# A change to a kernel

A Trainium2 kernel in raw Bass. Each change is traced through the code before it is run; then its result is given, and at the end why.

## The inputs

From the reference program:

~~~python
kernel_name = 'mk_decoder_postln_d1_seqx_r8_27dd03'
~~~

The reference program's inputs, by name, type and shape:

~~~text
x: float32 [16, 128, 256]
fside_S2_0: float32 [128]
ctx_2048: float32 [16, 128, 256]
L0_attn_w_qkv: float32 [256, 6144]
L0_attn_w_gates: float32 [256, 16]
L0_attn_w_out: float32 [2048, 256]
L0_xattn_k: float32 [16, 256]
L0_ffn_wg_router: float32 [32, 256]
L0_ffn_w_gate: float32 [32, 256, 176]
L0_ffn_w_up: float32 [32, 256, 176]
L0_ffn_w_down: float32 [32, 176, 256]
L0_ffn_ws_gate: float32 [256, 352]
L0_ffn_ws_up: float32 [256, 352]
L0_ffn_ws_down: float32 [352, 256]
~~~

## The kernel

This version passes the check below. Parts that the changes do not touch are left out, as marked.

~~~python
from contextlib import ExitStack
import concourse.bass as bass
from concourse import mybir
F32 = mybir.dt.float32
F32R = mybir.dt.float32r
U32 = mybir.dt.uint32
I32 = mybir.dt.int32
ALU = mybir.AluOpType
ACT = mybir.ActivationFunctionType
AX = mybir.AxisListType
P = 128
LN_EPS = 1e-5
GB = 4
class Scope:
    def __init__(self, nc, ctx, prefix):
        self.nc, self.ctx, self.prefix = nc, ctx, prefix
    def sb(self, name, shape, dt=F32):
        return self.ctx.enter_context(self.nc.sbuf_tensor(self.prefix + name, shape, dt))
    def ps(self, name, shape, dt=F32):
        return self.ctx.enter_context(self.nc.psum_tensor(self.prefix + name, shape, dt))
    def sem(self, name):
        return self.ctx.enter_context(self.nc.semaphore(self.prefix + name))
# ... lines 23 to 26 left out
def layer_norm(dve, x, out, stats, agg, std, rstd, steps, std_ready, n_before, tick):
    count = x.shape[1]
    for n in range(count):
        last = dve.bn_stats(stats[:, n, :], x[:, n, :])
# ... lines 31 to 33 left out
        last = dve.bn_aggr(agg[:, n, :], stats[:, n, :])
# ... lines 35 to 38 left out
    for n in range(count):
        last = dve.tensor_scalar(out[:, n, :], x[:, n, :], agg[:, n, 0:1], rstd[:, n:n + 1],
                                 ALU.subtract, ALU.mult)
# ... lines 42 to 48 left out
def attention_stage(nc, ident, eps, x, w_qkv, w_gates, w_out, x1, fills, copies):
    B, N, D = x.shape
    H = w_gates.shape[1]
    DH = w_qkv.shape[1] // (3 * H)
    G = B // GB
    KB = D // P
# ... lines 55 to 61 left out
    NCH = w_qkv.shape[1] // CH
# ... lines 63 to 65 left out
    assert (N, DH, T, HG * DH, H // HG, WOH * D, KB * CH) == (P, P, 512, 512, GB, 1024, 1024)
# ... lines 67 to 71 left out
    with ExitStack() as ctx:
        s = Scope(nc, ctx, "at_")
        w_hi, w_lo = s.sb("w_hi", [P, KB, 3 * H * DH], F32R), s.sb("w_lo", [P, KB, 3 * H * DH], F32R)
        wo_hi, wo_lo = s.sb("wo_hi", [P, H, D], F32R), s.sb("wo_lo", [P, H, D], F32R)
# ... lines 76 to 90 left out
        x_for_T = s.sb("x_for_T", [P, GB, D])
        x_res, x_out = (raw[:, n, :].rearrange("p (b c) -> p b c", b=GB) for n in range(2))
        ps_qv, ps_k, ps_s, ps_oT = (s.ps(n, [P, T]) for n in ("ps_qv", "ps_k", "ps_s", "ps_oT"))
        ps_o, ps_acc = s.ps("ps_o", [P, GB, D]), s.ps("ps_acc", [P, GB, D])
# ... lines 95 to 97 left out
        gates_loaded, hi_split, lo_split, ones_ready, causal_ready = (
            s.sem(n) for n in ("gates_loaded", "hi_split", "lo_split", "ones_ready", "causal_ready"))
# ... lines 100 to 126 left out
        def for_groups(eng, group):
            group(0, True, False)
            with eng.Fori(1, G - 1) as g:
                group(g, False, False)
            group(G - 1, False, True)
        block = ctx.enter_context(nc.Block())
        @block.sync
        def _(sp):
            sp.dma_start(x_for_T[:], x_in[:, 0:GB, :]).then_inc(x_for_T_loaded, 16)
            sp.dma_start(wg_raw[:], wg_in).then_inc(gates_loaded, 16)
            for n, (src, _, _, k) in enumerate(chunks):
                if n >= NRAW:
                    sp.wait_ge(hi_split, n - NRAW + 2)
                    sp.wait_ge(lo_split, n - NRAW + 2)
                sp.dma_start(raw_chunk(n, k), src).then_inc(raw_loaded[n % NRAW], 16)
            sp.wait_ge(hi_split, len(chunks) + 1)
            sp.wait_ge(lo_split, len(chunks) + 1)
            for dst, src in copies:
                sp.dma_start(dst, src).then_inc(filled, 16)
            FR = 12
            def fill(g):
                for dst, row in fills:
                    width = dst.shape[1]
                    share = dst.shape[0] // G
                    for n in range(share // (P * FR)):
                        sp.dma_start(dst[bass.ds(g * share + n * P * FR, P * FR), :]
                                     .rearrange("(p r) w -> p r w", p=P),
                                     row[:].unsqueeze(1).broadcast_to([P, FR, width])).then_inc(filled, 16)
            def group(g, first, last):
                if not first:
                    sp.wait_ge(sum_ready, g)
                sp.dma_start(x_res, x_in[:, bass.ds(g * GB, GB), :]).then_inc(x_res_loaded, 16)
                if not last:
                    sp.wait_ge(xT_in_psum, g + 1)
                    sp.dma_start(x_for_T[:], x_in[:, bass.ds(g * GB + GB, GB), :]).then_inc(x_for_T_loaded, 16)
# ... lines 162 to 164 left out
            def store(g):
                sp.wait_ge(x1_ready, g + 1)
                sp.dma_start(x1_out[:, bass.ds(g * GB, GB), :], x_out).then_inc(x1_stored, 16)
# ... lines 168 to 170 left out
            sp.wait_ge(filled, 16 * (len(copies) + sum(dst.shape[0] // (P * FR) for dst, _ in fills)))
        @block.tensor
        def _(pe):
            pe.wait_ge(ones_ready, 1)
            def wait_for_chunks(count):
                pe.wait_ge(hi_split, count + 1)
                pe.wait_ge(lo_split, count + 1)
# ... lines 178 to 189 left out
            def transposes(g):
                pe.wait_ge(x_for_T_loaded, g * 16 + 16)
                for k in range(KB):
                    for b in range(GB):
                        last = pe.transpose(ps_xT[k][:, b * N:(b + 1) * N], x_for_T[:, b, k * P:(k + 1) * P], ident)
# ... lines 195 to 209 left out
            def group(g, first_group, last_group):
                made = EARLY
                for h in range(H + 2):
# ... lines 213 to 224 left out
                    if h >= 2:
# ... lines 226 to 228 left out
                        for b in range(GB):
                            last = pe.transpose(ps_oT[:, b * N:(b + 1) * N], o_norm[:, b, :], ident)
# ... lines 231 to 284 left out
        def _(act):
            def split_chunk(n):
                _, hi, _, k = chunks[n]
                act.wait_ge(raw_loaded[n % NRAW], 16 * (n // NRAW + 1))
                act.activation(hi, raw_chunk(n, k), ACT.Copy).then_inc(hi_split, 1)
# ... lines 290 to 292 left out
            def split_xT(g):
                act.wait_ge(xT_in_psum, g + 1)
                for k in range(KB):
                    last = act.activation(xT_hi[:, k, :], ps_xT[k][:], ACT.Copy)
# ... lines 297 to 302 left out
            def group(g, first_group, last_group):
                for h in range(H + 2):
                    if h == H and not last_group:
                        split_xT(g + 1)
                    if h < H:
                        act.wait_ge(q_in_psum, g * H + h + 1)
                        act.activation(qT[:], ps_qv[:], ACT.Copy).then_inc(q_ready, 1)
                    if h >= 2:
                        act.wait_ge(oT_in_psum, g * H + h - 1)
                        act.activation(oT_hi[:], ps_oT[:], ACT.Copy).then_inc(oT_hi_ready, 1)
# ... lines 313 to 332 left out
            act.activation(wg_hi[:], wg_raw[:], ACT.Copy).then_inc(hi_split, 1)
# ... lines 334 to 338 left out
        def _(pool):
            pool.wait_ge(ones_ready, 2)
            pool.affine_select(out=causal[:], in_=causal[:], compare_op=ALU.is_ge, fill=0.0, base=0,
# ... lines 342 to 350 left out
        def _(dve):
            dve.memset(v[:, :, :, :, DH:VW], 1.0).then_inc(ones_ready, 1)
            dve.memset(causal[:], 1.0).then_inc(ones_ready, 1)
            def split_chunk(n):
                _, hi, lo, k = chunks[n]
                dve.wait_ge(hi_split, n + 2)
                dve.tensor_tensor(lo, raw_chunk(n, k), hi.bitcast(F32), ALU.subtract).then_inc(lo_split, 1)
            def layer_norm_end(g):
# ... lines 359 to 361 left out
                for b in range(GB):
                    last = dve.tensor_scalar(x_out[:, b, :], x_out[:, b, :], agg[:, b, 0:1], rstd[:, b:b + 1],
                                             ALU.subtract, ALU.mult)
# ... lines 365 to 368 left out
            def split_xT(g):
                dve.wait_ge(xT_hi_ready, g + 1)
                for k in range(KB):
                    last = dve.tensor_tensor(xT_lo[:, k, :], ps_xT[k][:], xT_hi[:, k, :].bitcast(F32), ALU.subtract)
# ... lines 373 to 379 left out
            def group(g, first_group, last_group):
                made = EARLY
                for h in range(H + 2):
                    if h == H and not last_group:
                        split_xT(g + 1)
                    if h >= 2:
                        dve.wait_ge(oT_hi_ready, g * H + h - 1)
                        dve.tensor_tensor(oT_lo[:], ps_oT[:], oT_hi[:].bitcast(F32), ALU.subtract)\
# ... lines 388 to 417 left out
                if first_group:
                    dve.wait_ge(lo_split, len(chunks) + 1)
# ... lines 420 to 440 left out
            dve.wait_ge(hi_split, 1)
            dve.tensor_tensor(wg_lo[:], wg_raw[:], wg_hi[:].bitcast(F32), ALU.subtract).then_inc(lo_split, 1)
# ... lines 443 to 449 left out
def convolution_stage(nc, ident, eps, x1, ctx_in, skip_in, padded_kernels, x2):
    B, C, L = x1.shape
    H = padded_kernels.shape[1]
# ... lines 453 to 458 left out
    RESULT, SKIP, ADD_X, ADD_SKIP, ADD_BOTH, STATS, MEANS, RSTD, TRANSPOSES = 3, 4, 2, 4, 9, 7, 8, 10, 9
# ... lines 460 to 463 left out
    toeplitz_src = bass.AP(padded_kernels.tensor, P, [[row - 1, P], [P + L, H], [1, L]])
    with ExitStack() as ctx:
        s = Scope(nc, ctx, "cv_")
# ... lines 467 to 494 left out
        def for_groups(eng, group, end):
            group(0, True, False)
            with eng.Fori(1, G - 1) as g:
# ... lines 498 to 500 left out
        block = ctx.enter_context(nc.Block())
        @block.sync
        def _(sp):
            def load_for_T(g):
                sp.dma_start(x_for_T[:], x1_src[:, bass.ds(g * GB, GB), :]).then_inc(xT_loaded, 16)
                sp.dma_start(c_for_T[:], ctx_src[:, bass.ds(g * GB, GB), :]).then_inc(cT_loaded, 16)
            def load_res(g):
                sp.dma_start(x_res[:].rearrange("p (b l) -> p b l", b=GB), x1_src[:, bass.ds(g * GB, GB), :])\
                  .then_inc(x_res_loaded, 16)
                sp.dma_start(c_res[:].rearrange("p (b l) -> p b l", b=GB), ctx_src[:, bass.ds(g * GB, GB), :])\
# ... lines 511 to 527 left out
        def _(pe):
            def transposes(g):
                for src, loaded, bank, done in ((x_for_T, xT_loaded, ps_v, v_in_psum),
                                                (c_for_T, cT_loaded, ps_c, c_in_psum)):
                    pe.wait_ge(loaded, g * 16 + 16)
                    for lb in range(LB):
                        for b in range(GB):
                            last = pe.transpose(bank[:, (lb * GB + b) * C:(lb * GB + b + 1) * C],
                                                src[:, b, lb * P:(lb + 1) * P], ident)
                    last.then_inc(done, 1)
            def result_end(g):
                pe.wait_ge(vT_ready, g + 1)
                pe.wait_ge(head_out, g * H + H)
                for b in range(GB):
                    for lb in range(LB):
                        last = pe.transpose(ps_v[:, b * L + lb * P:b * L + (lb + 1) * P], outT[:, lb, b, :], ident)
# ... lines 544 to 579 left out
        def _(act):
            def copies(g):
                act.wait_ge(v_in_psum, g + 1)
                act.activation(vT[:, bass.ds(g % 2, 1)].rearrange("p a n c -> p (a n c)"), ps_v[:], ACT.Copy)\
                   .then_inc(vT_ready, 1)
                act.wait_ge(c_in_psum, g + 1)
                act.activation(cT[:, bass.ds(g % 2, 1)].rearrange("p a n c -> p (a n c)"), ps_c[:], ACT.Copy)\
                   .then_inc(cT_ready, 1)
            def end(g):
# ... lines 589 to 591 left out
                for b in range(GB):
                    last = act.activation(x2[:, bass.ds(g * GB + b, 1), :].rearrange("p b l -> p (b l)"), total[:, b, :],
# ... lines 594 to 604 left out
        def _(pool):
# ... lines 606 to 608 left out
            pool.affine_select(out=grid, in_=grid, compare_op=ALU.is_ge, fill=0.0, base=0,
                               pattern=[[-NI, H], [0, NI]], channel_multiplier=1).then_inc(band_steps, 1)
            pool.wait_ge(band_steps, 2)
            pool.affine_select(out=grid, in_=grid, compare_op=ALU.is_ge, fill=0.0, base=NI - 1,
# ... lines 613 to 619 left out
            def group(g, first, last):
# ... lines 621 to 623 left out
                for h in range(H):
# ... lines 625 to 627 left out
                    v_h = vT[:, bass.ds(g % 2, 1), :, ch].rearrange("p a n i -> p (a n) i").unsqueeze(3)
                    c_h = cT[:, bass.ds(g % 2, 1), :, ch].rearrange("p a n i -> p (a n) i").unsqueeze(2)
# ... lines 630 to 642 left out
        def _(dve):
# ... lines 644 to 674 left out
            parts = {ADD_X: add_x, ADD_SKIP: multiply_skip, STATS: statistics, MEANS: means, RSTD: scale_and_shift}
            def end(g):
                for part in parts.values():
                    part(g)
            def group(g, first, last):
                full = [P, NT, NI, NI]
                dve.wait_ge(cT_ready, g + 1)
                for h in range(H + 1):
                    if h < H:
                        ch = slice(h * NI, (h + 1) * NI)
                        c_i = cT[:, bass.ds(g % 2, 1), :, ch].rearrange("p a n i -> p (a n) i").unsqueeze(3)
# ... lines 686 to 698 left out
                    if h in parts and not first:
                        parts[h](g - 1)
            dve.wait_ge(skip_loaded, 16)
            dve.wait_ge(same_head_ready, 1)
            dve.tensor_scalar(skip_sum[:], same_head[:], skip[:], None, ALU.mult).then_inc(skip_sum_ready, 1)
            for_groups(dve, group, end)
TOP_K = 6
# ... lines 706 to 712 stand in the diff
    F = ws_gate.shape[1]
    KB = D // P
    CAP = (queues.shape[0] - BLOCK) // E
    W = D + 2
    T = GB * N
    NCHUNK = B // GB
    NROWS = 4
    FB = [(f, min(P, F - f)) for f in range(0, F, P)]
    assert CAP == CAP_FACTOR * (B * N * TOP_K // E) and CAP == 3 * BLOCK and B * E == 512
    with ExitStack() as ctx:
        s = Scope(nc, ctx, "rt_")
        x2T = s.sb("x2T", [P, KB, B * N])
        router, routerT = s.sb("router", [E, D]), s.sb("routerT", [P, KB, E])
        gate_w, up_w, down_w = s.sb("gate_w", [P, KB, F]), s.sb("up_w", [P, KB, F]), s.sb("down_w", [P, len(FB), D])
# ... lines 727 to 738 left out
        before = s.sb("before", [P, B + 1, E])
# ... lines 740 to 749 left out
        ps_yT, ps_y = s.ps("ps_yT", [P, KB, T]), s.ps("ps_y", [P, 2, D])
# ... lines 751 to 754 left out
        router_loaded, weights_loaded = s.sem("router_loaded"), s.sem("weights_loaded")
# ... lines 756 to 767 left out
            find_at[GB * (c - 1) - 2] = c
        block = ctx.enter_context(nc.Block())
        @block.sync
        def _(sp):
            sp.dma_start(router[:], wg_router).then_inc(router_loaded, 16)
            sp.dma_start(gate_w[:], ws_gate.rearrange("(k p) f -> p k f", p=P)).then_inc(weights_loaded, 16)
# ... lines 774 to 779 stand in the diff
            for k in range(KB):
                last = pe.transpose(ps_router[:, k * E:(k + 1) * E], router[:, k * P:(k + 1) * P], ident[0:E, 0:E])
            last.then_inc(routerT_in_psum, 1)
            def transposes(c):
                if c >= 2:
                    pe.wait_ge(x2T_ready, c - 1)
                for k in range(KB):
                    for b in range(GB):
                        last = pe.transpose(ps_x2T[c % 2][k][:, b * N:(b + 1) * N],
                                            x2_nat[:, c * GB + b, k * P:(k + 1) * P], ident)
# ... lines 790 to 820 left out
            pe.wait_ge(weights_loaded, 16 * (2 + len(FB)))
            def gate_up(n):
# ... lines 823 to 830 left out
            def down(n):
# ... lines 832 to 843 left out
            def back(c, half):
# ... lines 845 to 847 left out
                for b in range(2):
                    for k in range(KB):
                        tok = slice((half * 2 + b) * N, (half * 2 + b + 1) * N)
                        last = pe.transpose(ps_y[:, b, k * P:(k + 1) * P], sharedT[:, k, tok], ident)
                last.then_inc(y_in_psum, 1)
            total = NCHUNK * len(FB)
            gate_up(0)
            gate_up(1)
            for n in range(total):
# ... lines 857 to 860 left out
                down(n)
                if n + 2 < total:
                    gate_up(n + 2)
# ... lines 864 to 867 left out
        def copy_result(act, c):
# ... lines 869 to 871 left out
            act.activation(sharedT[:], ps_yT[:], ACT.Copy).then_inc(yT_ready, 1)
        @block.scalar
        def _(act):
            act.wait_ge(routerT_in_psum, 1)
            act.activation(routerT[:].rearrange("p k e -> p (k e)"), ps_router, ACT.Copy)\
               .then_inc(routerT_ready, 1)
            def copy_x2T(c):
                act.wait_ge(x2T_in_psum, c + 1)
                for k in range(KB):
                    last = act.activation(x2T[:, k, c * T:(c + 1) * T], ps_x2T[c % 2][k][:], ACT.Copy)
# ... lines 882 to 890 left out
            for n in range(NCHUNK * len(FB)):
                c, size = n // len(FB), FB[n % len(FB)][1]
                act.wait_ge(gu_in_psum, n + 1)
                if n >= 2:
                    act.wait_ge(hidden_ready, n - 1)
                act.activation(silu[0:size, n % 2, :], ps_g[n % 2][0:size, :], ACT.Silu).then_inc(silu_ready, 1)
# ... lines 897 to 902 stand in the diff
            pool.wait_ge(iotas, 1)
            pool.affine_select(out=earlier[:], in_=earlier[:], compare_op=ALU.is_gt, fill=0.0, base=0,
                               pattern=[[1, P]], channel_multiplier=-1).then_inc(constants, 1)
            pool.memset(ones[:], 1.0).then_inc(constants, 1)
            pool.iota(expert_no[:], [[1, E]], base=0, channel_multiplier=0,
                      allow_small_or_imprecise_dtypes=True).then_inc(constants, 1)
            pool.iota(queue_start[:], [[CAP, E]], base=0, channel_multiplier=0,
                      allow_small_or_imprecise_dtypes=True).then_inc(constants, 1)
            pool.iota(tags[:, :, :, 1], [[N * TOP_K, B], [1, TOP_K]], base=0, channel_multiplier=TOP_K,
                      allow_small_or_imprecise_dtypes=True).then_inc(constants, 1)
            for b in range(B):
                turn, buf = divmod(b, NROWS)
                pool.wait_ge(rows_ready[buf], turn + 1)
                for k in range(TOP_K):
                    pool.indirect_dma_start(queues, bass.IndirectOffsetOnAxis(ap=rows_i[buf][:, k:k + 1], axis=0),
                                            rows[buf][:, k, :], None, bounds_check=E * CAP - 1,
                                            oob_is_err=False).then_inc(rows_scattered[buf], 16)
            for buf in range(NROWS):
                pool.wait_ge(rows_scattered[buf], 16 * TOP_K * (B // NROWS))
        @block.vector
        def _(dve):
# ... lines 924 to 932 left out
            def choose(c):
# ... lines 934 to 943 left out
                dve.tensor_tensor(shifted[:, seqs], logits[:, seqs], top[:, seqs, 0:1].broadcast_to([P, GB, E]),
                                  ALU.subtract).then_inc(shifted_ready, 1)
                dve.tensor_tensor(top_shifted[:, seqs], top[:, seqs], top[:, seqs, 0:1].broadcast_to([P, GB, 8]),
                                  ALU.subtract).then_inc(shifted_ready, 1)
# ... lines 948 to 966 left out
            def find_places(c):
                seqs = slice(c * GB, (c + 1) * GB)
                dve.wait_ge(places_in_psum, c + 1)
                for b in range(GB):
                    at = c * GB + b
                    step(dve.tensor_tensor(before[:, at + 1, :], before[:, at, :], ps_places[:, 1, b, :], ALU.add))
# ... lines 973 to 982 left out
            def make_plan():
# ... lines 984 to 986 left out
                step(dve.tensor_tensor(pairs_sum[:], pairs_sum[:], pairs[:], ALU.subtract))
# ... lines 988 to 993 left out
                step(dve.tensor_copy(plan, packed[:]))
            def make_rows(b):
                turn, buf = divmod(b, NROWS)
                if turn >= 1:
                    dve.wait_ge(rows_scattered[buf], 16 * TOP_K * turn)
                dve.tensor_copy(rows[buf][:, :, 0:D], x2_nat[:, b, :].unsqueeze(1).broadcast_to([P, TOP_K, D]))
                dve.tensor_copy(rows[buf][:, :, D:W], tags[:, b])
                dve.tensor_copy(rows_i[buf][:], place_i[:, b, :]).then_inc(rows_ready[buf], 1)
            def make_hidden(n):
                size = FB[n % len(FB)][1]
                dve.wait_ge(silu_ready, n + 1)
                dve.tensor_tensor(hidden[0:size, n % 2, :], silu[0:size, n % 2, :], ps_u[n % 2][0:size, :], ALU.mult)\
                   .then_inc(hidden_ready, 1)
            def make_sum(c, half):
# ... lines 1008 to 1013 stand in the diff
            weigh(0)
            find_places(0)
            make_rows(0)
            make_rows(1)
            choose(1)
# ... lines 1019 to 1025 left out
                    weigh(find_at[n])
                    find_places(find_at[n])
                make_hidden(n)
                make_rows(b)
                if n >= len(FB) and n % len(FB) < 2:
                    make_sum(n // len(FB) - 1, n % len(FB))
# ... lines 1032 to 1062 stand in the diff
        hidden_lo = [s.sb(f"hidden_lo{h}", [P, BLOCK], F32R) for h in range(2)]
        tags = [s.sb(f"tags{h}", [P, SUB, 2]) for h in range(2)]
        number = [s.sb(f"number{h}", [P, SUB], U32) for h in range(2)]
        out = [[s.sb(f"out{h}{n}", [P, D]) for n in range(SUB)] for h in range(2)]
        tick = s.sb("tick", [P, 3])
        size = (FT, P)
        ps_rowsT = s.ps("ps_rowsT", [P, KB, BLOCK])
        ps_gate, ps_up, ps_tail = (s.ps(n, [P, 512]) for n in ("ps_gate", "ps_up", "ps_tail"))
        ps_out = [s.ps(f"ps_out{n}", [P, 512]) for n in range(SUB)]
        ps_unused = s.ps("ps_unused", [P, 512])
        gate_sum = (ps_tail[0:FT, 0:BLOCK], ps_gate[:, 0:BLOCK])
        up_sum = (ps_tail[HALF:HALF + FT, 0:BLOCK], ps_up[:, 0:BLOCK])
# ... lines 1075 to 1083 stand in the diff
        out_in_psum = [s.sem(f"out_in_psum{n}") for n in range(SUB)]
        out_ready = [s.sem(f"out_ready{n}") for n in range(SUB)]
        scattered = [[s.sem(f"scattered{h}{n}") for n in range(SUB)] for h in range(2)]
        number_ready, tick_ready = s.sem("number_ready"), s.sem("tick_ready")
        def read_plan(eng, turn):
            word = eng.value_load(plan[0:1, bass.ds(turn, 1)], min_val=0, max_val=MAXPAIRS * E * 4 ** NW)
            return word // 4 ** NW, [word // 4 ** w % 4 for w in range(NW)]
        def count_pairs(eng):
            start, counts = read_plan(eng, E // NW - 1)
# ... lines 1093 to 1095 left out
        def for_blocks(eng, body, after_expert=None):
            with eng.Fori(0, E // NW) as turn:
                start, counts = read_plan(eng, turn)
                for w in range(NW):
                    with eng.Fori(0, counts[w]) as q:
                        for h in range(2):
                            body(start + q, h, w, turn, q)
# ... lines 1103 to 1128 stand in the diff
                block = e * MAXB + 2 * q + h
                if h == 1:
                    block = block + q * (E * MAXB - MAXB - e * MAXB)
                sp.reg_mov(row_register, block * BLOCK)
                first_row = sp.snap(row_register, min_val=0, max_val=E * MAXB * BLOCK)
                sp.wait_ge(tags_taken, n)
                load_rows(first_row, h)
            def next_weights(w, turn, start):
                e = turn * NW + w
# ... lines 1138 to 1154 stand in the diff
                pe.wait_ge(rows_loaded[h], m * 16 + 16)
                for k in range(KB):
                    for a in range(SUB):
                        last = pe.transpose(ps_rowsT[:, k, a * P:(a + 1) * P], rows[h][:, a, k * P:(k + 1) * P], ident)
                last.then_inc(rowsT_in_psum, 1)
            def body(m, h, w, turn, q):
# ... lines 1161 to 1169 left out
                e = turn * NW + w
                w_hi, w_lo = main[w]
                wt_hi, wt_lo = (t[:].rearrange("p k a f -> p k (a f)") for t in tail[w])
                pe.wait_ge(rowsT_hi_ready, n + 1)
                pe.wait_ge(hi_split, e + 1)
                pe.wait_ge(lo_split, e + 1)
                pe.wait_ge(down_lo_split, m + 1)
# ... lines 1177 to 1180 left out
                for out, hi, lo in sums:
                    sums_hi(out, hi, lo)
                pe.wait_ge(rowsT_lo_ready, n + 1)
                for k, (out, hi, _) in enumerate(sums):
                    last = sums_lo(out, hi)
# ... lines 1186 to 1188 left out
                down_products(n, 1 - h, w if h == 1 else (w + NW - 1 + q) % NW)
            def down_products(n, h, w):
                for a in range(SUB):
                    pe.wait_ge(out_ready[a], n)
                def products(f, hidden_part, rows_, weights):
                    for a in range(SUB):
                        last = pe.matmul(ps_out[a][:, 0:D], hidden_part[0:rows_, a * P:(a + 1) * P],
                                         weights[0:rows_, bass.ds(w, 1), :], start=f == "first", stop=f == "last")
# ... lines 1197 to 1199 left out
                hi, lo = down_split
                tail_hi, tail_lo = down_tail_split
                products("first", hidden_hi[h][:, 1, :], P, hi)
                products("", hidden_hi[h][:, 1, :], P, lo)
                products("", hidden_hi[h][:, 0, :], FT, tail_lo)
                pe.wait_ge(hidden_lo_ready, n * 2 + 2)
                products("", hidden_lo[h][:], P, hi)
                products("last", hidden_hi[h][:, 0, :], HALF + FT, tail_hi)
            def expert_done(w, turn, start):
                pe.transpose(ps_unused[0:HALF, 0:P], ident[:, 0:HALF], ident)\
                  .then_inc(weights_used, 1)
            transpose_rows(0, 0)
            pe.wait_ge(pads_ready, 1)
            for_blocks(pe, body, after_expert=expert_done)
            down_products(2 * count_pairs(pe), 1, NW - 1)
        @block.scalar
        def _(act):
            def copy_rowsT(n):
                act.wait_ge(rowsT_in_psum, n + 1)
                act.activation(rowsT_hi[:], ps_rowsT[:], ACT.Copy).then_inc(rowsT_hi_ready, 1)
            def results_out(m, h):
                n = 2 * m + h
                act.wait_ge(tags_taken, n + 1)
                for a in range(SUB):
                    act.wait_ge(scattered[1 - h][a], m * 16)
                    act.wait_ge(out_in_psum[a], n + 1)
                    act.activation(out[1 - h][a][:], ps_out[a][:, 0:D], ACT.Copy, scale=tags[1 - h][:, a, 0:1])\
                       .then_inc(out_ready[a], 1)
            def body(m, h, w, turn, q):
                n = 2 * m + h
                for f in range(2):
                    act.wait_ge(sums_in_psum, n * 2 + f + 1)
                    act.activation(silu[0:size[f], f, :], gate_sum[f], ACT.Silu).then_inc(silu_ready, 1)
                copy_rowsT(n + 1)
                act.wait_ge(out_in_psum[SUB - 1], n)
                for f in range(2):
                    act.wait_ge(hidden_ready, n * 2 + f + 1)
# ... lines 1237 to 1255 stand in the diff
        @block.gpsimd
# ... lines 1257 to 1263 stand in the diff
                pool.tensor_copy(part[:, NW - 1, :], zeros[:, 0, :])
            for part in down_tail_split:
                last = pool.tensor_copy(part[:, NW - 1, :], zeros[0:part.shape[0], 0, :])
# ... lines 1267 to 1277 stand in the diff
            def results_out(n, h):
                pool.wait_ge(number_ready, n + 1)
                for a in range(SUB):
                    pool.wait_ge(out_ready[a], n + 1)
                    pool.wait_ge(tick_ready, n * SUB + a + 1)
                    pool.tensor_tensor(tick[:, 1:2], tick[:, 0:1], tick[:, 0:1], ALU.mult).then_inc(tick_ready, 1)
                    pool.indirect_dma_start(results, bass.IndirectOffsetOnAxis(ap=number[h][:, a:a + 1], axis=0), out[h][a][:],
                                            None, bounds_check=results.shape[0] - 1, oob_is_err=False)\
                        .then_inc(scattered[h][a], 16)
            for_blocks(pool, body, after_expert=lambda w, turn, start:
                       split_lo((w + AHEAD) % NW, turn * NW + w + AHEAD))
# ... lines 1289 to 1294 left out
        def _(dve):
            def take_tags(m, h):
                dve.wait_ge(rows_loaded[h], m * 16 + 16)
                dve.tensor_copy(tags[h][:], rows[h][:, :, D:W]).then_inc(tags_taken, 1)
            def subtract_rowsT(n):
                dve.wait_ge(rowsT_hi_ready, n + 1)
                dve.tensor_tensor(rowsT_lo[:], ps_rowsT[:], rowsT_hi[:].bitcast(F32), ALU.subtract)\
                   .then_inc(rowsT_lo_ready, 1)
# ... lines 1303 to 1312 stand in the diff
                    dve.wait_ge(scattered[1 - h][a], m * 16)
                dve.tensor_copy(number[1 - h][:], tags[1 - h][:, :, 1]).then_inc(number_ready, 1)
            def body(m, h, w, turn, q):
                n = 2 * m + h
                for f in range(2):
                    dve.wait_ge(silu_ready, n * 2 + f + 1)
# ... lines 1319 to 1322 left out
                dve.tensor_tensor(hidden_hi[h][HALF:HALF + FT, 0, :], hidden[0:FT, 0, :],
                                  hidden_hi[h][0:FT, 0, :].bitcast(F32), ALU.subtract).then_inc(hidden_lo_ready, 1)
                dve.wait_ge(hidden_hi_ready, n * 2 + 4)
                dve.tensor_tensor(hidden_lo[h][:], hidden[:, 1, :], hidden_hi[h][:, 1, :].bitcast(F32), ALU.subtract)\
                   .then_inc(hidden_lo_ready, 1)
                if h == 0:
                    split_down_lo((w + 1) % NW, turn * NW + w + 1, m + 1)
                take_numbers(m, h)
# ... lines 1331 to 1349 stand in the diff
            pairs = count_pairs(dve)
            take_numbers(pairs, 0)
def combination_stage(nc, eps, base, results, out):
    _, B, D = base.shape
    NBUF = 4
    res_in = results.rearrange("(b p k) c -> b p k c", p=P, k=TOP_K)
    with ExitStack() as ctx:
        s = Scope(nc, ctx, "co_")
        res = s.sb("res", [P, NBUF, TOP_K, D])
        summed, normed = s.sb("summed", [P, 2, D]), s.sb("normed", [P, 2, D])
        stats, agg = s.sb("stats", [P, 1, 6]), s.sb("agg", [P, 1, 2])
        std, rstd, tick = s.sb("std", [P, 1]), s.sb("rstd", [P, 1]), s.sb("tick", [P, 1])
        loaded = [s.sem(f"loaded{n}") for n in range(NBUF)]
# ... lines 1363 to 1366 left out
        block = ctx.enter_context(nc.Block())
        @block.sync
        def _(sp):
            with sp.Fori(0, B // NBUF) as turn:
                for n in range(NBUF):
                    b = turn * NBUF + n
                    sp.wait_ge(tile_summed[n], turn)
                    sp.dma_start(res[:, n], res_in[bass.ds(b, 1)].rearrange("b p k c -> p (b k) c"))\
                      .then_inc(loaded[n], 16)
        @block.scalar
        def _(act):
            with act.Fori(0, B // 2) as pair:
                for half in range(2):
# ... lines 1380 to 1382 left out
                    act.dma_start(out[bass.ds(b, 1)].rearrange("b p c -> p (b c)"), normed[:, half])\
# ... lines 1384 to 1387 left out
        def _(dve):
            with dve.Fori(0, B // NBUF) as turn:
                for n in range(NBUF):
                    b = turn * NBUF + n
                    half = n % 2
                    dve.wait_ge(loaded[n], turn * 16 + 16)
# ... lines 1394 to 1397 left out
                    dve.tensor_tensor(summed[:, half], summed[:, half],
                                      base[:, bass.ds(b, 1), :].rearrange("p b c -> p (b c)"), ALU.add).then_inc(tile_summed[n], 1)
                    dve.wait_ge(tile_summed[n], turn + 1)
                    dve.wait_ge(stored[half], (turn * 2 + n // 2) * 16)
                    layer_norm(dve, summed[:, half:half + 1], normed[:, half:half + 1], stats, agg, std, rstd,
                               ln_steps, std_ready, b, tick[:]).then_inc(normed_ready, 1)
def build(nc, x, skip, context, w_qkv, w_gates, w_out, k, wg_router, w_gate, w_up, w_down, ws_gate, ws_up,
          ws_down, out):
    B, N, D = x.shape
    E = w_gate.shape[0]
    capacity = CAP_FACTOR * (B * N * TOP_K // E)
    x1 = nc.dram_tensor("x1", [B, N, D], F32).ap()
    padded_kernels = nc.dram_tensor("padded_kernels", [P, k.shape[0], P + k.shape[1]], F32).ap()
    queues = nc.dram_tensor("queues", [E * capacity + BLOCK, D + 2], F32).ap()
    results = nc.dram_tensor("results", [B * N * TOP_K, D], F32).ap()
    with ExitStack() as ctx:
        s = Scope(nc, ctx, "")
        identity, eps = s.sb("identity", [P, P]), s.sb("eps", [P, 1])
        plan = s.sb("plan", [1, E // 4], I32)
        filler, zero_row = s.sb("filler", [P, D + 2]), s.sb("zero_row", [P, D])
        ones_written, identity_ready, fillers_ready = (
            s.sem(n) for n in ("ones_written", "identity_ready", "fillers_ready"))
        with nc.Block() as block:
            @block.gpsimd
            def _(pool):
                pool.memset(identity[:], 1.0).then_inc(ones_written, 1)
                pool.wait_ge(ones_written, 1)
                pool.affine_select(out=identity[:], in_=identity[:], compare_op=ALU.is_equal, fill=0.0, base=0,
                                   pattern=[[-1, P]], channel_multiplier=1).then_inc(identity_ready, 1)
            @block.vector
            def _(dve):
                dve.memset(eps[:], LN_EPS)
                dve.memset(filler[:, 0:D + 1], 0.0)
                dve.memset(filler[:, D + 1:D + 2], float(FAR))
                dve.memset(zero_row[:], 0.0)
        H, L = k.shape
        pads = (padded_kernels[:, :, 0:P], zero_row[:, 0:P].unsqueeze(1).broadcast_to([P, H, P]))
        kernels = (padded_kernels[:, :, P:P + L], k.unsqueeze(0).broadcast_to([P, H, L]))
        empty_block = (queues[E * capacity:, :].rearrange("(p r) w -> p r w", p=P),
                       filler[:].unsqueeze(1).broadcast_to([P, BLOCK // P, D + 2]))
        attention_stage(nc, identity[:], eps[:], x, w_qkv, w_gates, w_out, x1,
                        [(queues[0:E * capacity, :], filler), (results, zero_row)], [pads, kernels, empty_block])
# ... lines 1440 to 1447 stand in the diff
        "L0_ffn_ws_down"]
_OUTS = [((16, 128, 256), "float32")]
def kernel(**inputs):
    import numpy as _np
    import concourse.bacc as _bacc
# ... lines 1453 to 1456 left out
    for name in _INS:
        a = _np.ascontiguousarray(inputs[name])
        arrays[f"in_{name}_dram"] = a
        args.append(nc.dram_tensor(f"in_{name}_dram", a.shape, _mybir.dt.from_np(a.dtype), kind="ExternalInput").ap())
    for i, (shape, dtype) in enumerate(_OUTS):
        dt = _mybir.dt.from_np(_np.dtype(dtype))
        args.append(nc.dram_tensor(f"out_{i}_dram", shape, dt, kind="ExternalOutput").ap())
    build(nc, *args)
    r = _run(nc, [arrays], core_ids=[0])
    return r.results[0]["out_0_dram"]
~~~

## The check

Each version is built for the chip and then run in the instruction-level simulator with its race detector on. The run must end, and the outputs must be finite and agree with the reference within bounds. A version can fail by a data race, a semaphore race, a deadlock, NaN or inf, wrong values, a read of memory that it has not written, or a refusal by the build. The simulator fills memory that was never written with NaN and refuses most reads of bytes that still belong to an earlier tile.

## Change 1, to the kernel above

~~~diff
--- before.py
+++ after.py
@@ -706,7 +706,7 @@
 CAP_FACTOR = 2
 BLOCK = 256
 FAR = 1 << 20
-def routing_stage(nc, ident, x2_nat, wg_router, ws_gate, ws_up, ws_down, queues, base, plan):
+def routing_stage(nc, ident, x2_nat, wg_router, ws_gate, ws_up, ws_down, queues, base, plan, weights):
     _, B, D = x2_nat.shape
     N = P
     E = wg_router.shape[0]
@@ -774,6 +774,9 @@
             sp.dma_start(up_w[:], ws_up.rearrange("(k p) f -> p k f", p=P)).then_inc(weights_loaded, 16)
             for n, (f, size) in enumerate(FB):
                 sp.dma_start(down_w[0:size, n, :], ws_down[f:f + size, :]).then_inc(weights_loaded, 16)
+            sp.wait_ge(weights.gaps_zeroed, 1)
+            for w in range(len(weights.loaded)):
+                weights.load(sp, w, w)
         @block.tensor
         def _(pe):
             pe.wait_ge(router_loaded, 16)
@@ -897,6 +900,8 @@
                 if n % len(FB) == 0 and n:
                     copy_result(act, c - 1)
             copy_result(act, NCHUNK - 1)
+            for w in range(weights.AHEAD):
+                weights.split_hi(act, w, 0)
         @block.gpsimd
         def _(pool):
             pool.memset(earlier[:], 1.0).then_inc(iotas, 1)
@@ -1008,6 +1013,7 @@
                 dve.wait_ge(y_in_psum, 2 * c + half + 1)
                 seqs = slice(c * GB + 2 * half, c * GB + 2 * half + 2)
                 dve.tensor_tensor(base[:, seqs, :], ps_y[:], x2_nat[:, seqs, :], ALU.add).then_inc(summed_ready, 1)
+            weights.zero_gaps(dve)
             step(dve.memset(before[:, 0, :], 0.0))
             step(dve.memset(one_row[:], 1.0))
             choose(0)
@@ -1032,31 +1038,75 @@
             make_sum(NCHUNK - 1, 0)
             make_sum(NCHUNK - 1, 1)
             make_plan()
-def expert_stage(nc, ident, queues, w_gate, w_up, w_down, plan, results):
-    E, D, F = w_gate.shape
+            dve.wait_ge(weights.hi_split, 1)
+            weights.split_lo(dve, 0, (2, 3)).then_inc(weights.down_lo_split, 1)
+NW = 4
+class ExpertWeights:
+    LOADS = 5 * 16
+    AHEAD = 2
+    def __init__(self, s, w_gate, w_up, w_down):
+        self.w_gate, self.w_up, self.w_down = w_gate, w_up, w_down
+        _, D, F = w_gate.shape
+        KB = D // P
+        FT = self.FT = F - P
+        HALF = self.HALF = P // 2
+        self.gate_up = [s.sb(f"gate_up{n}", [P, KB, 2, F]) for n in range(NW)]
+        self.down = [s.sb(f"down{n}", [P, D]) for n in range(NW)]
+        self.down_tail = [s.sb(f"down_tail{n}", [HALF + FT, D]) for n in range(NW)]
+        self.main, self.tail = (
+            [[s.sb(f"{name}_{part}{n}", shape, F32R) for part in ("hi", "lo")] for n in range(NW)]
+            for name, shape in (("main", [P, KB, 2, P]), ("tail", [P, KB, 2, HALF])))
+        self.down_split, self.down_tail_split = (
+            [s.sb(f"{name}_{part}", [rows_, NW, D], F32R) for part, rows_ in (("hi", rows_hi), ("lo", rows_lo))]
+            for name, rows_hi, rows_lo in (("down", P, P), ("down_tail", HALF + FT, FT)))
+        self.loaded = [s.sem(f"weights_loaded{n}") for n in range(NW)]
+        self.hi_split, self.lo_split = s.sem("hi_split"), s.sem("lo_split")
+        self.down_lo_split = s.sem("down_lo_split")
+        self.gaps_zeroed = s.sem("gaps_zeroed")
+    def zero_gaps(self, dve):
+        for t in self.down_tail:
+            last = dve.memset(t[:], 0.0)
+        last.then_inc(self.gaps_zeroed, 1)
+    def load(self, sp, w, e):
+        F = P + self.FT
+        for src, k in ((self.w_gate, 0), (self.w_up, 1)):
+            sp.dma_start(self.gate_up[w][:, :, k, :], src[bass.ds(e, 1)].rearrange("e (k p) f -> p (e k) f", p=P))\
+              .then_inc(self.loaded[w], 16)
+        sp.dma_start(self.down[w][:], self.w_down[bass.ds(e, 1), 0:P, :].rearrange("e p c -> p (e c)"))\
+          .then_inc(self.loaded[w], 16)
+        for at in (0, self.HALF):
+            sp.dma_start(self.down_tail[w][at:at + self.FT, :],
+                         self.w_down[bass.ds(e, 1), P:F, :].rearrange("e p c -> p (e c)")).then_inc(self.loaded[w], 16)
+    def parts(self, w):
+        return [(self.gate_up[w][:, :, :, 0:P], [t[:] for t in self.main[w]]),
+                (self.gate_up[w][:, :, :, P:], [t[:, :, :, 0:self.FT] for t in self.tail[w]]),
+                (self.down[w][:], [t[:, w, :] for t in self.down_split]),
+                (self.down_tail[w][:], [t[:, w, :] for t in self.down_tail_split])]
+    def split_hi(self, act, w, turn):
+        act.wait_ge(self.loaded[w], turn * self.LOADS + self.LOADS)
+        for src, (hi, _) in self.parts(w):
+            last = act.activation(hi, src, ACT.Copy)
+        last.then_inc(self.hi_split, 1)
+    def split_lo(self, eng, w, parts):
+        for n in parts:
+            src, (hi, lo) = self.parts(w)[n]
+            rows_ = lo.shape[0]
+            last = eng.tensor_tensor(lo, src[0:rows_], hi[0:rows_].bitcast(F32), ALU.subtract)
+        return last
+def expert_stage(nc, ident, queues, weights, plan, results):
+    E, D, F = weights.w_gate.shape
     KB = D // P
     MAXB = (queues.shape[0] // BLOCK - 1) // E
     MAXPAIRS = 2
     SUB = BLOCK // P
-    FT = F - P
-    HALF = P // 2
+    FT, HALF, AHEAD = weights.FT, weights.HALF, weights.AHEAD
     W = D + 2
-    NW = 4
-    LOADS = 5 * 16
-    AHEAD = 2
     assert 0 < FT <= HALF and SUB == 2 and KB * BLOCK == 512 and E % NW == 0
     with ExitStack() as ctx:
         s = Scope(nc, ctx, "ex_")
         rows = [s.sb(f"rows{h}", [P, SUB, W]) for h in range(2)]
         rowsT_hi, rowsT_lo = s.sb("rowsT_hi", [P, KB, BLOCK], F32R), s.sb("rowsT_lo", [P, KB, BLOCK], F32R)
-        gate_up = [s.sb(f"gate_up{n}", [P, KB, 2, F]) for n in range(NW)]
-        down = [s.sb(f"down{n}", [P, D]) for n in range(NW)]
-        down_tail = [s.sb(f"down_tail{n}", [HALF + FT, D]) for n in range(NW)]
-        main, tail = ([[s.sb(f"{name}_{part}{n}", shape, F32R) for part in ("hi", "lo")] for n in range(NW)]
-                      for name, shape in (("main", [P, KB, 2, P]), ("tail", [P, KB, 2, HALF])))
-        down_split, down_tail_split = (
-            [s.sb(f"{name}_{part}", [rows_, NW, D], F32R) for part, rows_ in (("hi", rows_hi), ("lo", rows_lo))]
-            for name, rows_hi, rows_lo in (("down", P, P), ("down_tail", HALF + FT, FT)))
+        main, tail, down_split, down_tail_split = weights.main, weights.tail, weights.down_split, weights.down_tail_split
         zeros, far = s.sb("zeros", [P, 2, BLOCK]), s.sb("far", [P, SUB, 2])
         silu, hidden = s.sb("silu", [P, 2, BLOCK]), s.sb("hidden", [P, 2, BLOCK])
         hidden_hi = [s.sb(f"hidden_hi{h}", [P, 2, BLOCK], F32R) for h in range(2)]
@@ -1075,9 +1125,8 @@
         rows_loaded = [s.sem(f"rows_loaded{h}") for h in range(2)]
         rowsT_in_psum, rowsT_hi_ready, rowsT_lo_ready, tags_taken = (
             s.sem(n) for n in ("rowsT_in_psum", "rowsT_hi_ready", "rowsT_lo_ready", "tags_taken"))
-        weights_loaded = [s.sem(f"weights_loaded{n}") for n in range(NW)]
-        hi_split, lo_split, weights_used = (s.sem(n) for n in ("hi_split", "lo_split", "weights_used"))
-        down_lo_split = s.sem("down_lo_split")
+        hi_split, lo_split, down_lo_split = weights.hi_split, weights.lo_split, weights.down_lo_split
+        weights_used = s.sem("weights_used")
         constants_ready, pads_ready = s.sem("constants_ready"), s.sem("pads_ready")
         sums_in_psum, silu_ready, hidden_ready, hidden_hi_ready, hidden_lo_ready = (
             s.sem(n) for n in ("sums_in_psum", "silu_ready", "hidden_ready", "hidden_hi_ready", "hidden_lo_ready"))
@@ -1103,26 +1152,12 @@
                     if after_expert:
                         after_expert(w, turn, start)
                     start = start + counts[w]
-        def split_parts(w):
-            return [(gate_up[w][:, :, :, 0:P], [t[:] for t in main[w]]),
-                    (gate_up[w][:, :, :, P:F], [t[:, :, :, 0:FT] for t in tail[w]]),
-                    (down[w][:], [t[:, w, :] for t in down_split]),
-                    (down_tail[w][:], [t[:, w, :] for t in down_tail_split])]
         block = ctx.enter_context(nc.Block())
         @block.sync
         def _(sp):
             def load_rows(first_row, h):
                 sp.dma_start(rows[h][:], queues[bass.ds(first_row, BLOCK), :].rearrange("(a p) w -> p a w", p=P))\
                   .then_inc(rows_loaded[h], 16)
-            def load_weights(w, e):
-                for src, k in ((w_gate, 0), (w_up, 1)):
-                    sp.dma_start(gate_up[w][:, :, k, :], src[bass.ds(e, 1)].rearrange("e (k p) f -> p (e k) f", p=P))\
-                      .then_inc(weights_loaded[w], 16)
-                sp.dma_start(down[w][:], w_down[bass.ds(e, 1), 0:P, :].rearrange("e p c -> p (e c)"))\
-                  .then_inc(weights_loaded[w], 16)
-                for at in (0, HALF):
-                    sp.dma_start(down_tail[w][at:at + FT, :], w_down[bass.ds(e, 1), P:F, :].rearrange("e p c -> p (e c)"))\
-                      .then_inc(weights_loaded[w], 16)
             def body(m, h, w, turn, q):
                 n = 2 * m + h
                 e = turn * NW + w
@@ -1138,17 +1173,14 @@
                 sp.wait_ge(hi_split, e + 1)
                 sp.wait_ge(lo_split, e + 1)
                 sp.wait_ge(down_lo_split, start + 1)
-                load_weights(w, (e + NW) % E)
-            sp.wait_ge(constants_ready, 1)
-            for w in range(NW):
-                load_weights(w, w)
+                weights.load(sp, w, (e + NW) % E)
             row_register = nc.alloc_register(sp.engine, "first_row")
             for_blocks(sp, body, after_expert=next_weights)
             blocks_in_all = 2 * count_pairs(sp)
             sp.wait_ge(tags_taken, blocks_in_all)
             load_rows(0, 0)
             for w in range(NW):
-                sp.wait_ge(weights_loaded[w], LOADS * (E // NW + 1))
+                sp.wait_ge(weights.loaded[w], weights.LOADS * (E // NW + 1))
         @block.tensor
         def _(pe):
             def transpose_rows(m, h):
@@ -1237,19 +1269,12 @@
                     act.activation(hidden_hi[h][0:size[f], f, :], hidden[0:size[f], f, :], ACT.Copy)\
                        .then_inc(hidden_hi_ready, 1)
                 results_out(m, h)
-            def split_hi(w, turn):
-                act.wait_ge(weights_loaded[w], turn * LOADS + LOADS)
-                for src, (hi, _) in split_parts(w):
-                    last = act.activation(hi, src, ACT.Copy)
-                last.then_inc(hi_split, 1)
             def split_ahead(w, turn, start):
                 act.wait_ge(weights_used, turn * NW + w)
-                split_hi((w + AHEAD) % NW, turn + (w + AHEAD) // NW)
-            act.wait_ge(constants_ready, 4)
+                weights.split_hi(act, (w + AHEAD) % NW, turn + (w + AHEAD) // NW)
+            act.wait_ge(constants_ready, 3)
             act.wait_ge(tick_ready, 1)
             act.activation(tick[:, 2:3], tick[:, 0:1], ACT.Silu)
-            split_hi(0, 0)
-            split_hi(1, 0)
             copy_rowsT(0)
             for_blocks(act, body, after_expert=split_ahead)
             results_out(count_pairs(act), 0)
@@ -1257,7 +1282,7 @@
         def _(pool):
             pool.memset(tick[:], 0.0).then_inc(tick_ready, 1)
             pool.wait_ge(tick_ready, 1)
-            pool.wait_ge(constants_ready, 2)
+            pool.wait_ge(constants_ready, 1)
             for part in [t[:, k, :, FT:HALF] for w in range(NW) for t in tail[w] for k in range(KB)]:
                 pool.tensor_copy(part, zeros[:, :, 0:HALF - FT])
             for part in down_split:
@@ -1267,11 +1292,7 @@
             last.then_inc(pads_ready, 1)
             def split_lo(w, e):
                 pool.wait_ge(hi_split, e + 1)
-                for src, (hi, lo) in split_parts(w)[:2]:
-                    last = pool.tensor_tensor(lo, src, hi.bitcast(F32), ALU.subtract)
-                last.then_inc(lo_split, 1)
-            split_lo(0, 0)
-            split_lo(1, 1)
+                weights.split_lo(pool, w, (0, 1)).then_inc(lo_split, 1)
             def body(m, h, w, turn, q):
                 n = 2 * m + h
                 results_out(n, 1 - h)
@@ -1303,10 +1324,7 @@
             def split_down_lo(w, e, before):
                 dve.wait_ge(hi_split, e + 1)
                 dve.wait_ge(down_lo_split, before)
-                for src, (hi, lo) in split_parts(w)[2:]:
-                    rows_ = lo.shape[0]
-                    last = dve.tensor_tensor(lo, src[0:rows_], hi[0:rows_].bitcast(F32), ALU.subtract)
-                last.then_inc(down_lo_split, 1)
+                weights.split_lo(dve, w, (2, 3)).then_inc(down_lo_split, 1)
             def take_numbers(m, h):
                 dve.wait_ge(tags_taken, 2 * m + h + 1)
                 for a in range(SUB):
@@ -1331,19 +1349,15 @@
                 dve.wait_ge(number_ready, n + 1)
                 dve.wait_ge(out_ready[SUB - 1], n + 1)
                 take_tags(*next_block(m, h))
-            for w in range(NW):
-                last = dve.memset(down_tail[w][:], 0.0)
-            last.then_inc(constants_ready, 1)
             dve.memset(zeros[:], 0.0).then_inc(constants_ready, 1)
             dve.memset(far[:], float(FAR)).then_inc(constants_ready, 1)
-            dve.wait_ge(constants_ready, 3)
+            dve.wait_ge(constants_ready, 2)
             dve.tensor_copy(hidden_hi[0][0:HALF, 0, :], zeros[0:HALF, 0, :]).then_inc(constants_ready, 1)
             dve.tensor_copy(tags[1][:], far[:]).then_inc(tags_taken, 1)
             dve.tensor_copy(hidden_hi[1][0:HALF, 0, :], zeros[0:HALF, 0, :]).then_inc(hidden_hi_ready, 1)
             dve.tensor_copy(hidden_hi[1][:, 1, :], zeros[:, 1, :]).then_inc(hidden_hi_ready, 1)
             dve.tensor_copy(hidden_hi[1][HALF:P, 0, :], zeros[HALF:P, 0, :]).then_inc(hidden_lo_ready, 1)
             dve.tensor_copy(hidden_lo[1][:], zeros[:, 0, :]).then_inc(hidden_lo_ready, 1)
-            split_down_lo(0, 0, 0)
             subtract_rowsT(0)
             take_tags(0, 0)
             for_blocks(dve, body)
@@ -1440,8 +1454,9 @@
         x2 = s.sb("x2", [P, B, D])
         convolution_stage(nc, identity[:], eps[:], x1, context, skip, padded_kernels, x2[:])
         base = s.sb("base", [P, B, D])
-        routing_stage(nc, identity[:], x2[:], wg_router, ws_gate, ws_up, ws_down, queues, base[:], plan[:])
-        expert_stage(nc, identity[:], queues, w_gate, w_up, w_down, plan[:], results)
+        weights = ExpertWeights(Scope(nc, ctx, "ew_"), w_gate, w_up, w_down)
+        routing_stage(nc, identity[:], x2[:], wg_router, ws_gate, ws_up, ws_down, queues, base[:], plan[:], weights)
+        expert_stage(nc, identity[:], queues, weights, plan[:], results)
         combination_stage(nc, eps[:], base[:], results, out)
 _INS = ["x", "fside_S2_0", "ctx_2048", "L0_attn_w_qkv", "L0_attn_w_gates", "L0_attn_w_out", "L0_xattn_k",
         "L0_ffn_wg_router", "L0_ffn_w_gate", "L0_ffn_w_up", "L0_ffn_w_down", "L0_ffn_ws_gate", "L0_ffn_ws_up",
~~~

### Trace

1. The hunks in order.
 - `routing_stage` takes `weights`.
 - Routing SP waits `gaps_zeroed` 1, then loads experts 0..3 into slots 0..3.
 - Routing ScalarE appends `split_hi` for slots 0 and 1.
 - Routing VectorE starts with `zero_gaps`, and after `make_plan()` waits `hi_split` 1 and splits parts 2 and 3 of slot 0, incrementing `down_lo_split`.
 - New class `ExpertWeights`: buffers, semaphores `loaded[4]`, `hi_split`, `lo_split`, `down_lo_split`, `gaps_zeroed`, and the helpers.
 - `expert_stage` aliases these. Its allocations, SP's prologue loads, ScalarE's two `split_hi` calls, Pool's `split_lo(0, 0)` and `split_lo(1, 1)`, and VectorE's gap memsets and `split_down_lo(0, 0, 0)` all go.
 - The `constants_ready` thresholds drop from 4, 2, 3 to 3, 1, 2.
 - `build` creates `weights` in the outer scope, after `base`.

2. Space. B*E = 512 with B = 16 gives E = 32, and D = 256 gives KB = 2. Per partition the weights take 64F bytes of `gate_up` (at most 12 KiB with F up to 192), 4 KiB `down`, 4 KiB `down_tail`, 16 KiB `main`, 8 KiB `tail`, 8 KiB `down_split` and 8 KiB `down_tail_split`, so about 60 KiB now live beside the routing buffers. Visible routing items include `x2T` 16 KiB and `rows` about 24 KiB, with `x2` and `base` 16 KiB each outside. Several allocations are left out, so the full total cannot be formed; the visible parts stand well below the roughly 208 KiB that the Trainium skill's SBUF page gives as usable.

3. `gaps_zeroed`. Could a load into `down_tail` meet the memset? VectorE memsets four tiles and increments on the last. SP waits 1 before any `weights.load`. The later tail DMAs write rows 0..FT-1 and HALF..HALF+FT-1 of the same tiles. VectorE's queue is strict FIFO by the skill, and the increment sits on the last memset. The order is the one the removed code used, with `constants_ready` in place of `gaps_zeroed`. It closes on `sp.wait_ge(weights.gaps_zeroed, 1)`.

4. `loaded[w]`. Five DMAs of 16 make 80 = `LOADS`. `split_hi(act, 0, 0)` waits 80, the full count. Expert SP later adds 80 per expert of that slot, and its final wait is 80 * (8 + 1) = 720: one load in routing and eight from `next_weights`. The counts agree.

5. `constants_ready`. The increments are now zeros (1), far (2), `hidden_hi[0]` copy (3). Pool waits 1 and reads `zeros`; VectorE waits 2 before its copies; ScalarE waits 3. All three match, and no reader of the removed memset's increment remains.

6. `hi_split`. ScalarE in routing makes 1 and 2. In the expert stage `split_ahead` adds one after each expert, for expert e + 2. PE's `hi_split >= e + 1` is met for e = 0 and 1 from routing. Pool's pads write `t[:, k, :, FT:HALF]` and slot 3 of the down splits, while the early splits wrote columns 0:FT and slots 0 and 1: disjoint.

7. `down_lo_split`. Routing VectorE waits `hi_split` 1 and increments to 1, replacing `split_down_lo(0, 0, 0)`. PE's first body waits `down_lo_split >= m + 1` = 1, which is met. In the body with h = 0, m = 0, `split_down_lo(1, 1, 1)` waits `hi_split` 2 and `down_lo_split` 1: met. Parts 2 and 3 of slot 0 therefore have their low halves.

8. `lo_split`, the remaining semaphore. Who makes parts 0 and 1 (`main` and `tail` low halves) of slots 0 and 1? The old lines were Pool's `split_lo(0, 0)` and `split_lo(1, 1)`; both are deleted. The routing hunks add `split_hi` on ScalarE and `split_lo(dve, 0, (2, 3)).then_inc(weights.down_lo_split, 1)` on VectorE. Neither touches `lo_split` nor the low halves of parts 0 and 1. The hunk offsets confirm it: `-897 +900` grows by 2 to give `-1008 +1013`, so no line is added in routing's Pool block. In the expert Pool block the hunk runs straight from the definition of `split_lo` to `def body`.

9. The only remaining increment is `weights.split_lo(pool, w, (0, 1)).then_inc(lo_split, 1)`, called from Pool's `after_expert`, for expert e + 2 once Pool's loop over expert e ends. Old totals: 2 before the loop and 32 in it. New: 0 before, 32 in it. Before Pool finishes expert e the count is e, where PE wants e + 1.

10. First trip by hand. PE enters `body` with e = 0, n = 0: `pe.wait_ge(hi_split, 1)` is met, `pe.wait_ge(lo_split, 1)` finds 0 and stops before any sum. Pool in `body` n = 0 calls `results_out(0, 1)`, which waits `out_ready[a] >= 1`. ScalarE increments `out_ready` only in its own `results_out`, after `out_in_psum[a] >= 1`, and before that in the body it waits `sums_in_psum >= 1`. Both come from PE, after its blocked wait. Pool cannot reach `after_expert`, so `lo_split` stays 0: a closed cycle.

11. Could the cycle be escaped when `counts[0]` is 0? PE at any nonempty expert e wants e + 1 while Pool has made only e increments before finishing that expert. Any expert with a block stops the same way. 2048 tokens with six choices each fill queues, so some expert has blocks.

12. SP's `next_weights` also waits `lo_split >= e + 1`, reached only after Pool's loop of e, so it adds no way out. Engines stuck in the middle leave no other source of `lo_split`. Nothing reads the missing low halves, as the wait precedes `sums_hi` and `sums_lo`.

13. Weighing: the moved loads, gap memsets and high splits are ordered, and the thresholds agree. The two lost Pool splits leave PE's first expert body waiting for an increment that only comes after that body. This holds on every schedule, ahead of any output. The forecast is a hang in the expert stage.

Verdict before the run: it deadlocks (chance of passing: 2 in 100).

### Result

The version deadlocked.

~~~text
DeadlockException: Deadlock detected!
simulate(): machine quiescent with 7 timeline(s) still parked — deadlock:
  Core 0: ACT waits for PE, PE waits for PL, PL waits for DVE, DVE waits for ACT.
  The program has branches, so an instruction said to be still to come may never run.
  Core 0: ACT is stuck at I-8094 (Activation, kernel.py:1264): ex_sums_in_psum (Sem222) is 0 and must be >= 1. PE I-7432 (Matmult, kernel.py:1200) would add 1, but comes 15 instructions after I-7413, where PE is stuck; 15 more instructions would add to it.
  Core 0: PE is stuck at I-7413 (RegisterAlu, just before kernel.py:1196): ew_lo_split (Sem179) is 0 and must be >= 1. PL I-8590 (TensorTensor, kernel.py:1094) would add 1, but comes 23 instructions after I-8543, where PL is stuck; 3 more instructions would add to it.
  Core 0: PL is stuck at I-8543 (EventSemaphore, just before kernel.py:1304): ex_number_ready (Sem235) is 0 and must be >= 1. DVE I-8960 (TensorCopy, kernel.py:1332) would add 1, but comes 16 instructions after I-8928, where DVE is stuck; 8 more instructions would add to it.
  Core 0: DVE is stuck at I-8928 (TensorTensor, kernel.py:1337): ex_silu_ready (Sem223) is 0 and must be >= 1. ACT I-8094 (Activation, kernel.py:1264) would add 1, but ACT is stuck at it; 15 more instructions would add to it.
  Core 0: SP is stuck at I-9695 (FusedRegOps, just before kernel.py:1073): ew_lo_split (Sem179) is 0 and must be >= 1. PL I-8590 (TensorTensor, kernel.py:1094) would add 1, but comes 23 instructions after I-8543, where PL is stuck; 3 more instructions would add to it.
~~~

## Trying a fix

Steps 8 to 10 found this: PE I-7413 sees `ew_lo_split` 0, needing 1, and Pool I-8590 comes too late. One correction: Pool parks first on `ex_number_ready`, before `out_ready`. A repair must supply both low splits; routing's Pool queue keeps the move.

~~~diff
--- before.py
+++ after.py
@@ -925,4 +925,7 @@
             for buf in range(NROWS):
                 pool.wait_ge(rows_scattered[buf], 16 * TOP_K * (B // NROWS))
+            for w in range(weights.AHEAD):
+                pool.wait_ge(weights.hi_split, w + 1)
+                weights.split_lo(pool, w, (0, 1)).then_inc(weights.lo_split, 1)
         @block.vector
         def _(dve):
~~~

Routing's Pool now brings `lo_split` to 2 after `hi_split` reaches 1 and 2, so PE's wait for e + 1 is met at experts 0 and 1, and the total returns to 34. ScalarE needs nothing from these Pool splits, so no new cycle forms. They write only low parts 0 and 1; the later pads use other columns. The remaining risk is a second fault that the hang hid, such as loads crossing the stage boundary, which seems small. Chance of passing: 88 in 100.

The patched version passed the check.

The pass confirms that Pool's two splits in routing let PE through its first wait and that the total of 34 `lo_split` increments fits; no second fault showed, and the patched version was not run on a chip. It cures the fault, since the low halves are really written. It keeps the whole change; the two splits start after Pool's last `rows_scattered` waits. Restoring the two calls before expert Pool's `def body` is another place, not run.

## Why change 1 failed

The rule comes from the code: a wait must be able to reach its count through increments that do not themselves depend on that wait. Before the change, Pool's `split_lo(0, 0)` and `split_lo(1, 1)` ran ahead of `for_blocks`, so the first two counts needed nothing from an expert's body. A chip would hang too; the Trainium skill's page on debugging hangs lists unsatisfiable semaphore waits as a cause.

The trace in hindsight. The forecast was right, and by the right cause. Step 8 decided it by asking who makes parts 0 and 1 of slots 0 and 1, and steps 9 and 10 carried it to the closed cycle. Step 10 names `out_ready[a]` as Pool's wait; Pool stands earlier, at `pool.wait_ge(number_ready, n + 1)`, and the cycle then runs through VectorE. The space total in step 2 rested on left-out allocations; the build's success settles it. The pass of the patched version bears out steps 3 to 7, whose moved loads, memsets, high splits and thresholds it keeps. The empty-expert branch in step 11 was not what stopped the failing run.

To carry over. When prologue work moves to an earlier stage, list each deleted call that increments a semaphore and find its replacement by name, or check that every wait on that semaphore was lowered to match, as with `constants_ready`; here high halves and down low halves moved, while the gate and up low halves with `lo_split` did not, and the remaining producer ran only after its waiter.
